# A change to a kernel

A Trainium2 kernel in raw Bass. Each change is traced through the code before it is run; then its result is given, and at the end why.

## The inputs

From the reference program:

~~~python
kernel_name = 'mk_adaln_ffn_d1_seqx_r8_3508ba'
_drawn_inputs = setup_inputs
def setup_inputs(seed: int=0):
    np.random.seed(seed)
    _w = jnp.asarray
    def _rec_inputs():
        import jax
        import jax.numpy as jnp
        _rk = jax.random.key(seed)
        x = -7.109e-05 + 0.9999 * jax.random.normal(jax.random.fold_in(_rk, 1), (32, 32, 256), jnp.float32)
        _lenS = 32 - jax.random.randint(jax.random.fold_in(_rk, 7), (32,), 0, max(1, 32 // 4) + 1, jnp.int32)
        _lenS2 = 32 - jax.random.randint(jax.random.fold_in(_rk, 8), (32,), 0, max(1, 32 // 4) + 1, jnp.int32)
        itok_B_1_198 = jax.random.randint(jax.random.fold_in(_rk, 11), (32,), 1, 199, jnp.int32)
        return (x, itok_B_1_198)
    x, itok_B_1_198 = _rec_inputs()
    def _L0_cond_setup():
        import jax, jax.numpy as jnp
        import numpy as np
        B, C, T = (128, 32, 256)
        S, D = (200, 32)
        key = jax.random.key(seed)
        k1, k2, k3 = jax.random.split(key, 3)
        x = jax.random.normal(k1, (B, C, T), dtype=jnp.float32)
        conditions = jax.random.randint(k2, (B,), 0, S, dtype=jnp.int64)
        weights = jax.random.normal(k3, (S, C, D), dtype=jnp.float32) / jnp.sqrt(jnp.float32(C))
        return {'x': x, 'conditions': conditions, 'weights': weights}
    _L0_cond_all = _L0_cond_setup()
    _L0_cond_in = {k: v for k, v in _L0_cond_all.items() if k in ('weights',)}
    del _L0_cond_all
    def _L0_ffn_setup():
        import jax, jax.numpy as jnp
        import numpy as np
        TOP_K = 4
        key = jax.random.key(seed)
        ks = jax.random.split(key, 8)
        B, S, D, E, H, HS = (2, 256, 256, 16, 128, 512)
        scaled = lambda k, shape, fan: jax.random.normal(k, shape, jnp.float32) * fan ** (-0.5)
        return {'x': jax.random.normal(ks[0], (B, S, D), jnp.float32), 'w_router': scaled(ks[1], (D, E), D), 'we1': scaled(ks[2], (E, D, H), D), 'we3': scaled(ks[3], (E, D, H), D), 'we2': scaled(ks[4], (E, H, D), H), 'ws1': scaled(ks[5], (D, HS), D), 'ws3': scaled(ks[6], (D, HS), D), 'ws2': scaled(ks[7], (HS, D), HS)}
    _L0_ffn_all = _L0_ffn_setup()
    _L0_ffn_in = {k: v for k, v in _L0_ffn_all.items() if k in ('w_router', 'we1', 'we3', 'we2', 'ws1', 'ws3', 'ws2')}
    del _L0_ffn_all
    return {'x': x, 'itok_B_1_198': itok_B_1_198, 'L0_cond_weights': _L0_cond_in['weights'], 'L0_ffn_w_router': _L0_ffn_in['w_router'], 'L0_ffn_we1': _L0_ffn_in['we1'], 'L0_ffn_we3': _L0_ffn_in['we3'], 'L0_ffn_we2': _L0_ffn_in['we2'], 'L0_ffn_ws1': _L0_ffn_in['ws1'], 'L0_ffn_ws3': _L0_ffn_in['ws3'], 'L0_ffn_ws2': _L0_ffn_in['ws2']}
def setup_inputs(seed=0):
    import zlib
    import numpy as np
    out = dict(_drawn_inputs(seed))
    spreads = {}
    factors = {}
    for name, (base, spread) in spreads.items():
        noise = np.random.default_rng([zlib.crc32(name.encode()), seed]).standard_normal(out[name].shape)
        drawn = base * np.exp(spread * noise) if base else spread * noise
        out[name] = jnp.asarray(drawn.astype(out[name].dtype))
    for name, factor in factors.items():
        out[name] = (out[name] * factor).astype(out[name].dtype)
    return out
~~~

## The kernel

This version passes the check below.

~~~python
from contextlib import ExitStack
import numpy as np
import concourse.bass as bass
from concourse import mybir
ALU = mybir.AluOpType
ACT = mybir.ActivationFunctionType
AX = mybir.AxisListType
F32 = mybir.dt.float32
F32R = mybir.dt.float32r
I32 = mybir.dt.int32
U32 = mybir.dt.uint32
P = 128
TOP_K = 4
def adaln_ffn(nc, x, itok, cond_w, w_router, we1, we3, we2, ws1, ws3, ws2, out):
    B, C, D = x.shape
    S = cond_w.shape[0]
    E, _, H = we1.shape
    HS = ws1.shape[1]
    T = B * C
    KD = D // P
    TT = T // P
    Q = P // C
    HALF = T // 2
    TH = HALF // P
    NSH = HS // H
    UNITS = NSH + E
    WC = 2 * KD * H + D
    SLOTS = 4
    assert NSH == SLOTS and E % SLOTS == 0 and H == P and HALF == 512 and TH == 4
    with ExitStack() as ctx:
        def sb(name, shape, dt=F32):
            return ctx.enter_context(nc.sbuf_tensor(name, shape, dt))
        def sem(name):
            return ctx.enter_context(nc.semaphore(name))
        acc = sb("acc", [P, TT, D])
        itok_all = sb("itok_all", [P, B], I32)
        chan = sb("chan", [P, Q])
        chan_i = sb("chan_i", [P, Q], I32)
        gather_idx = sb("gather_idx", [P, TT], I32)
        cond_g = sb("cond_g", [P, TT, C])
        cond_bd = sb("cond_bd", [P, TT, P])
        y_hi = sb("y_hi", [P, KD, T], F32R)
        y_lo = sb("y_lo", [P, KD, T], F32R)
        wr = sb("wr", [P, KD, E])
        wr_hi = sb("wr_hi", [P, KD, E], F32R)
        wr_lo = sb("wr_lo", [P, KD, E], F32R)
        w_raw = sb("w_raw", [P, SLOTS, WC])
        zeros = sb("zeros", [P, WC])
        w_hi = sb("w_hi", [P, SLOTS, WC], F32R)
        w_lo = sb("w_lo", [P, SLOTS, WC], F32R)
        sil = sb("sil", [P, 2, HALF])
        g = sb("g", [P, 2, HALF])
        g_hi = sb("g_hi", [P, 2, HALF], F32R)
        g_lo = sb("g_lo", [P, 2, HALF], F32R)
        lg = sb("lg", [P, TT, E])
        lmax = sb("lmax", [P, TT])
        prob = sb("prob", [P, TT, E])
        psumv = sb("psumv", [P, TT])
        prec = sb("prec", [P, TT])
        top_v = sb("top_v", [P, TT, 8])
        top_i = sb("top_i", [P, TT, 8], U32)
        top_f = sb("top_f", [P, TT, 8])
        top_s = sb("top_s", [P, TT])
        top_r = sb("top_r", [P, TT])
        iota_i = sb("iota_i", [P, E], I32)
        iota_e = sb("iota_e", [P, E])
        pick = sb("pick", [P, TT, E])
        mask = sb("mask", [P, TT, E])
        cw = sb("cw", [P, E, TT])
        gate_ps = [ctx.enter_context(nc.psum_tensor(f"gate_ps{h}", [P, HALF], F32)) for h in range(2)]
        up_ps = [ctx.enter_context(nc.psum_tensor(f"up_ps{h}", [P, HALF], F32)) for h in range(2)]
        down_ps = [[ctx.enter_context(nc.psum_tensor(f"down_ps{h}{j}", [P, 2, D], F32)) for j in range(2)]
                   for h in range(2)]
        y_ps = [[gate_ps[h], up_ps[h]] for h in range(2)]
        lg_ps = down_ps[1][1]
        x_in = [sem(f"x_in{h}") for h in range(2)]
        itok_in = sem("itok_in")
        wr_in = sem("wr_in")
        iota_done = sem("iota_done")
        idx_done = sem("idx_done")
        gathered = [sem(f"gathered{h}") for h in range(2)]
        bd_zero = sem("bd_zero")
        bd_done = sem("bd_done")
        cond_done = sem("cond_done")
        y_hi_done = sem("y_hi_done")
        y_lo_done = sem("y_lo_done")
        wr_hi_done = sem("wr_hi_done")
        wr_lo_done = sem("wr_lo_done")
        lg_done = sem("lg_done")
        route = sem("route")
        exp_in = sem("exp_in")
        exp_done = sem("exp_done")
        w_in = [sem(f"w_in{k}") for k in range(SLOTS)]
        w_hi_done = sem("w_hi_done")
        w_split = sem("w_split")
        gate_done = sem("gate_done")
        up_done = sem("up_done")
        silu_done = sem("silu_done")
        g_done = sem("g_done")
        g_hi_done = sem("g_hi_done")
        g_lo_done = sem("g_lo_done")
        down_done = sem("down_done")
        added = sem("added")
        out_done = sem("out_done")
        x_tiles = x.rearrange("(g q) c t -> (q c) g t", q=Q)
        out_tiles = out.rearrange("(g q) c t -> (q c) g t", q=Q)
        cond_rows = cond_w.rearrange("s c d -> (s c) d")
        def w13(w, slot, m, k):
            at = (m * KD + k) * H
            return w[:, slot, at:at + H]
        def w2(w, slot):
            return w[:, slot, 2 * KD * H:WC]
        def groups(body):
            def run(eng):
                body(eng, 0, None)
                with eng.Fori(0, E // SLOTS) as i:
                    body(eng, (i + 1) * SLOTS, i * SLOTS)
            return run
        block = ctx.enter_context(nc.Block())
        @block.sync
        def _(sp):
            for h in range(2):
                sp.dma_start(acc[:, TH * h:TH * h + TH, :], x_tiles[:, TH * h:TH * h + TH, :]).then_inc(x_in[h], 16)
            def load(eng, unit, expert):
                for k in range(SLOTS):
                    n = unit + k
                    if expert is None:
                        s1, s3 = (w.rearrange("(k p) (s h) -> s p k h", p=P, h=H)[k] for w in (ws1, ws3))
                        s2 = ws2[k * H:(k + 1) * H, :]
                    else:
                        eng.wait_ge(w_split, n - SLOTS + 1)
                        s1, s3 = (w.rearrange("e (k p) h -> e p k h", p=P)[bass.ds(expert + k, 1)]
                                  .rearrange("e p k h -> (e p) k h") for w in (we1, we3))
                        s2 = we2[bass.ds(expert + k, 1)].rearrange("e h d -> (e h) d")
                    for m, s in enumerate((s1, s3)):
                        dst = w_raw[:, k, m * KD * H:(m + 1) * KD * H].rearrange("p (k h) -> p k h", k=KD)
                        eng.dma_start(dst, s).then_inc(w_in[k], 16)
                    eng.dma_start(w2(w_raw, k), s2).then_inc(w_in[k], 16)
            groups(load)(sp)
            for h in range(2):
                for j in range(2):
                    sp.wait_ge(added, 4 * (UNITS - 1) + 2 * h + j + 1)
                    t = TH * h + 2 * j
                    sp.dma_start(out_tiles[:, t:t + 2, :], acc[:, t:t + 2, :]).then_inc(out_done, 16)
            sp.wait_ge(out_done, 16 * 4)
        @block.gpsimd
        def _(pool):
            pool.iota(chan_i[:, :], pattern=[[-C, Q]], base=0, channel_multiplier=1).then_inc(iota_done, 1)
            pool.wait_ge(iota_done, 1)
            pool.iota(iota_i[:, :], pattern=[[1, E]], base=0, channel_multiplier=0).then_inc(iota_done, 1)
            pool.wait_ge(idx_done, Q)
            for t in range(TT):
                pool.indirect_dma_start(
                    cond_g[:, t, :], None, cond_rows,
                    bass.IndirectOffsetOnAxis(ap=gather_idx[:, t:t + 1], axis=0),
                ).then_inc(gathered[t // TH], 16)
            def split(eng, unit, expert):
                for k in range(SLOTS):
                    n = unit + k
                    eng.wait_ge(w_in[k], 48 * ((unit + SLOTS) // SLOTS) if expert is None else (expert + 2 * SLOTS) * (48 // SLOTS))
                    if expert is not None:
                        eng.wait_ge(down_done, 4 * (n - SLOTS + 1))
                    eng.tensor_tensor(w_hi[:, k, :], w_raw[:, k, :], zeros[:, :], ALU.add).then_inc(w_hi_done, 1)
                    eng.wait_ge(w_hi_done, n + 1)
                    eng.tensor_tensor(w_lo[:, k, :], w_raw[:, k, :], w_hi[:, k, :].bitcast(F32), ALU.subtract).then_inc(w_split, 1)
            pool.wait_ge(bd_zero, 2)
            groups(split)(pool)
        @block.scalar
        def _(act):
            act.dma_start(itok_all[:, :], itok.rearrange("(a b) -> a b", a=1).to_broadcast((P, B))).then_inc(itok_in, 16)
            act.dma_start(wr[:, :, :], w_router.rearrange("(k p) e -> p k e", p=P)).then_inc(wr_in, 16)
            act.wait_ge(wr_in, 16)
            act.activation(wr_hi[:, :, :], wr[:, :, :], ACT.Copy).then_inc(wr_hi_done, 1)
            for h in range(2):
                act.wait_ge(cond_done, h + 1)
                for k in range(KD):
                    act.activation(y_hi[:, k, h * HALF:(h + 1) * HALF], y_ps[h][k][:, :], ACT.Copy).then_inc(y_hi_done, 1)
            act.wait_ge(exp_in, 1)
            act.activation(prob[:, :, :], lg[:, :, :], ACT.Exp).then_inc(exp_done, 1)
            def activations(eng, unit, expert):
                for k in range(SLOTS):
                    for h in range(2):
                        s = (unit + k) * 2 + h
                        first = expert is None and k == 0
                        eng.wait_ge(gate_done, s + 1)
                        if not first:
                            eng.wait_ge(g_done, s - 1)
                        eng.activation(sil[:, h, :], gate_ps[h][:, :], ACT.Silu).then_inc(silu_done, 1)
                        eng.wait_ge(g_done, s + 1)
                        if not first:
                            eng.wait_ge(down_done, 2 * (s - 1))
                        eng.activation(g_hi[:, h, :], g[:, h, :], ACT.Copy).then_inc(g_hi_done, 1)
            groups(activations)(act)
        @block.vector
        def _(dve):
            dve.memset(cond_bd[:, :, :], 0.0).then_inc(bd_zero, 1)
            dve.memset(zeros[:, :], 0.0).then_inc(bd_zero, 1)
            dve.wait_ge(iota_done, 2)
            dve.tensor_copy(chan[:, :], chan_i[:, :]).then_inc(route, 1)
            dve.tensor_copy(iota_e[:, :], iota_i[:, :]).then_inc(route, 1)
            dve.wait_ge(route, 2)
            dve.wait_ge(itok_in, 16)
            for q in range(Q):
                r = slice(q * C, (q + 1) * C)
                dve.tensor_scalar(gather_idx[r, :], itok_all[r, q::Q], float(C), chan[r, q:q + 1], ALU.mult, ALU.add).then_inc(idx_done, 1)
            dve.wait_ge(wr_hi_done, 1)
            dve.tensor_tensor(wr_lo[:, :, :], wr[:, :, :], wr_hi[:, :, :].bitcast(F32), ALU.subtract).then_inc(wr_lo_done, 1)
            dve.wait_ge(bd_zero, 1)
            for h in range(2):
                dve.wait_ge(gathered[h], 16 * TH)
                for q in range(Q):
                    r = slice(q * C, (q + 1) * C)
                    t = slice(TH * h, TH * h + TH)
                    dve.tensor_copy(cond_bd[r, t, r], cond_g[r, t, :]).then_inc(bd_done, 1)
            for h in range(2):
                for k in range(KD):
                    dve.wait_ge(y_hi_done, KD * h + k + 1)
                    r = slice(h * HALF, (h + 1) * HALF)
                    dve.tensor_tensor(y_lo[:, k, r], y_ps[h][k][:, :], y_hi[:, k, r].bitcast(F32), ALU.subtract).then_inc(y_lo_done, 1)
            done = [2]
            def chain(ins):
                done[0] += 1
                ins.then_inc(route, 1)
                dve.wait_ge(route, done[0])
            def over_e(v):
                return v.rearrange("p (t a) -> p t a", a=1).to_broadcast((P, TT, E))
            dve.wait_ge(lg_done, 1)
            lg_v = lg_ps[:, 0, 0:TT * E].rearrange("p (t e) -> p t e", e=E)
            chain(dve.tensor_reduce(lmax[:, :], lg_v, AX.X, ALU.max))
            dve.tensor_tensor(lg[:, :, :], lg_v, over_e(lmax[:, :]), ALU.subtract).then_inc(exp_in, 1)
            dve.wait_ge(exp_done, 1)
            chain(dve.tensor_reduce(psumv[:, :], prob[:, :, :], AX.X, ALU.add))
            chain(dve.reciprocal(prec[:, :], psumv[:, :]))
            chain(dve.tensor_tensor(prob[:, :, :], prob[:, :, :], over_e(prec[:, :]), ALU.mult))
            for t in range(TT):
                chain(dve.max(top_v[:, t, :], prob[:, t, :]))
                chain(dve.max_index(top_i[:, t, :], top_v[:, t, :], prob[:, t, :]))
            chain(dve.tensor_copy(top_f[:, :, :], top_i[:, :, :]))
            chain(dve.tensor_reduce(top_s[:, :], top_v[:, :, 0:TOP_K], AX.X, ALU.add))
            chain(dve.reciprocal(top_r[:, :], top_s[:, :]))
            chain(dve.tensor_scalar(top_r[:, :], top_r[:, :], TOP_K / (TOP_K + 1.0), None, ALU.mult))
            iota_v = iota_e[:, :].rearrange("p (a e) -> p a e", a=1).to_broadcast((P, TT, E))
            for k in range(TOP_K):
                to = mask if k == 0 else pick
                chain(dve.tensor_tensor(to[:, :, :], iota_v, over_e(top_f[:, :, k]), ALU.is_equal))
                if k:
                    chain(dve.tensor_tensor(mask[:, :, :], mask[:, :, :], pick[:, :, :], ALU.add))
            chain(dve.tensor_tensor(mask[:, :, :], mask[:, :, :], prob[:, :, :], ALU.mult))
            chain(dve.tensor_tensor(cw[:, :, :].rearrange("p e t -> p t e"), mask[:, :, :], over_e(top_r[:, :]), ALU.mult))
            def add(eng, unit, expert, k, h):
                s = (unit + k) * 2 + h
                for j in range(2):
                    eng.wait_ge(down_done, 2 * s + j + 1)
                    for i in range(2):
                        t = TH * h + 2 * j + i
                        scale = 1.0 / (TOP_K + 1) if expert is None else \
                            cw[:, bass.ds(expert + k, 1), t:t + 1].rearrange("p a b -> p (a b)")
                        ins = eng.scalar_tensor_tensor(out=acc[:, t, :], in0=down_ps[h][j][:, i, :], scalar=scale,
                                                       in1=acc[:, t, :], op0=ALU.mult, op1=ALU.add)
                    ins.then_inc(added, 1)
            def gates(eng, unit, expert):
                for k in range(SLOTS):
                    for h in range(2):
                        s = (unit + k) * 2 + h
                        first = expert is None and k == 0
                        eng.wait_ge(silu_done, s + 1)
                        eng.wait_ge(up_done, s + 1)
                        if not first:
                            eng.wait_ge(g_hi_done, s - 1)
                            eng.wait_ge(g_lo_done, s - 1)
                        eng.tensor_tensor(g[:, h, :], sil[:, h, :], up_ps[h][:, :], ALU.mult).then_inc(g_done, 1)
                        eng.wait_ge(g_hi_done, s + 1)
                        if not first:
                            eng.wait_ge(down_done, 2 * (s - 1))
                        eng.tensor_tensor(g_lo[:, h, :], g[:, h, :], g_hi[:, h, :].bitcast(F32), ALU.subtract).then_inc(g_lo_done, 1)
                        add(eng, unit, expert, k, h)
            groups(gates)(dve)
        @block.tensor
        def _(pe):
            for h in range(2):
                pe.wait_ge(x_in[h], 16)
                pe.wait_ge(bd_done, Q * (h + 1))
                for t in range(TH * h, TH * h + TH):
                    for k in range(KD):
                        c = (t % TH) * P
                        last = pe.matmul(y_ps[h][k][:, c:c + P], acc[:, t, k * P:(k + 1) * P], cond_bd[:, t, :],
                                         start=True, stop=True)
                last.then_inc(cond_done, 1)
            pe.wait_ge(wr_hi_done, 1)
            pe.wait_ge(wr_lo_done, 1)
            pe.wait_ge(y_hi_done, 2 * KD)
            pe.wait_ge(y_lo_done, 2 * KD)
            for t in range(TT):
                for n, (a, b) in enumerate([(y_hi, wr_hi), (y_lo, wr_hi), (y_hi, wr_lo)]):
                    for k in range(KD):
                        last = pe.matmul(lg_ps[:, 0, t * E:(t + 1) * E], a[:, k, t * P:(t + 1) * P], b[:, k, :],
                                         start=(n == 0 and k == 0), stop=(n == 2 and k == KD - 1))
            last.then_inc(lg_done, 1)
            pairs = [(w_hi, y_hi), (w_hi, y_lo), (w_lo, y_hi)]
            def down(eng, unit, k, h, first):
                s = (unit + k) * 2 + h
                eng.wait_ge(g_hi_done, s + 1)
                eng.wait_ge(g_lo_done, s + 1)
                for j in range(2):
                    if not first:
                        eng.wait_ge(added, 2 * (s - 2) + j + 1)
                    for i in range(2):
                        c = (2 * j + i) * P
                        for n, (a, b) in enumerate([(g_hi, w_hi), (g_hi, w_lo), (g_lo, w_hi)]):
                            last = eng.matmul(down_ps[h][j][:, i, :], a[:, h, c:c + P], w2(b, k), start=(n == 0), stop=(n == 2))
                    last.then_inc(down_done, 1)
            def products(eng, unit, expert):
                for k in range(SLOTS):
                    eng.wait_ge(w_split, unit + k + 1)
                    for h in range(2):
                        s = (unit + k) * 2 + h
                        first = expert is None and k == 0
                        for m, (ps, free, ready) in enumerate([(gate_ps, silu_done, gate_done), (up_ps, g_done, up_done)]):
                            if not first:
                                eng.wait_ge(free, s - 1)
                            n = 0
                            for kd in range(KD):
                                for a, b in pairs:
                                    last = eng.matmul(ps[h][:, :], w13(a, k, m, kd), b[:, kd, h * HALF:(h + 1) * HALF],
                                                      start=(n == 0), stop=(n == 3 * KD - 1))
                                    n += 1
                            last.then_inc(ready, 1)
                        down(eng, unit, k, h, first)
            groups(products)(pe)
    return nc
_INS = ["x", "itok_B_1_198", "L0_cond_weights", "L0_ffn_w_router", "L0_ffn_we1", "L0_ffn_we3", "L0_ffn_we2",
        "L0_ffn_ws1", "L0_ffn_ws3", "L0_ffn_ws2"]
def kernel(**inputs):
    import concourse.bacc as bacc
    from concourse.bass_utils import run_bass_kernel_spmd
    nc = bacc.Bacc("TRN2", target_bir_lowering=False, num_devices=1)
    arrays, args = {}, []
    for name in _INS:
        a = np.ascontiguousarray(inputs[name])
        arrays[f"in_{name}"] = a
        args.append(nc.dram_tensor(f"in_{name}", a.shape, mybir.dt.from_np(a.dtype), kind="ExternalInput").ap())
    out = nc.dram_tensor("out", inputs["x"].shape, F32, kind="ExternalOutput").ap()
    adaln_ffn(nc, *args, out)
    return run_bass_kernel_spmd(nc, [arrays], core_ids=[0]).results[0]["out"]
~~~

## The check

Each version is built for the chip and then run in the instruction-level simulator with its race detector on. The run must end, and the outputs must be finite and agree with the reference within bounds. A version can fail by a data race, a semaphore race, a deadlock, NaN or inf, wrong values, a read of memory that it has not written, or a refusal by the build. The simulator fills memory that was never written with NaN and refuses most reads of bytes that still belong to an earlier tile.

## Change 1, to the kernel above

~~~diff
--- before.py
+++ after.py
@@ -26,6 +26,8 @@
     UNITS = NSH + E
     WC = 2 * KD * H + D
     SLOTS = 4
+    EXP_STEP = 3
+    LEAD = 2
     assert NSH == SLOTS and E % SLOTS == 0 and H == P and HALF == 512 and TH == 4
     with ExitStack() as ctx:
         def sb(name, shape, dt=F32):
@@ -66,7 +68,7 @@
         iota_e = sb("iota_e", [P, E])
         pick = sb("pick", [P, TT, E])
         mask = sb("mask", [P, TT, E])
-        cw = sb("cw", [P, E, TT])
+        cw = sb("cw", [P, UNITS, TT])
         gate_ps = [ctx.enter_context(nc.psum_tensor(f"gate_ps{h}", [P, HALF], F32)) for h in range(2)]
         up_ps = [ctx.enter_context(nc.psum_tensor(f"up_ps{h}", [P, HALF], F32)) for h in range(2)]
         down_ps = [[ctx.enter_context(nc.psum_tensor(f"down_ps{h}{j}", [P, 2, D], F32)) for j in range(2)]
@@ -91,6 +93,8 @@
         exp_in = sem("exp_in")
         exp_done = sem("exp_done")
         w_in = [sem(f"w_in{k}") for k in range(SLOTS)]
+        lead_hi = sem("lead_hi")
+        lead_split = sem("lead_split")
         w_hi_done = sem("w_hi_done")
         w_split = sem("w_split")
         gate_done = sem("gate_done")
@@ -155,14 +159,17 @@
                     bass.IndirectOffsetOnAxis(ap=gather_idx[:, t:t + 1], axis=0),
                 ).then_inc(gathered[t // TH], 16)
             def split(eng, unit, expert):
-                for k in range(SLOTS):
+                for k in range(LEAD if expert is None else 0, SLOTS):
                     n = unit + k
                     eng.wait_ge(w_in[k], 48 * ((unit + SLOTS) // SLOTS) if expert is None else (expert + 2 * SLOTS) * (48 // SLOTS))
                     if expert is not None:
                         eng.wait_ge(down_done, 4 * (n - SLOTS + 1))
-                    eng.tensor_tensor(w_hi[:, k, :], w_raw[:, k, :], zeros[:, :], ALU.add).then_inc(w_hi_done, 1)
+                    lead = LEAD if expert is None and k == LEAD else 0
+                    if lead:
+                        eng.wait_ge(lead_split, LEAD)
+                    eng.tensor_tensor(w_hi[:, k, :], w_raw[:, k, :], zeros[:, :], ALU.add).then_inc(w_hi_done, 1 + lead)
                     eng.wait_ge(w_hi_done, n + 1)
-                    eng.tensor_tensor(w_lo[:, k, :], w_raw[:, k, :], w_hi[:, k, :].bitcast(F32), ALU.subtract).then_inc(w_split, 1)
+                    eng.tensor_tensor(w_lo[:, k, :], w_raw[:, k, :], w_hi[:, k, :].bitcast(F32), ALU.subtract).then_inc(w_split, 1 + lead)
             pool.wait_ge(bd_zero, 2)
             groups(split)(pool)
         @block.scalar
@@ -171,17 +178,24 @@
             act.dma_start(wr[:, :, :], w_router.rearrange("(k p) e -> p k e", p=P)).then_inc(wr_in, 16)
             act.wait_ge(wr_in, 16)
             act.activation(wr_hi[:, :, :], wr[:, :, :], ACT.Copy).then_inc(wr_hi_done, 1)
-            for h in range(2):
+            for k in range(LEAD):
+                act.wait_ge(w_in[k], 48)
+                act.activation(w_hi[:, k, :], w_raw[:, k, :], ACT.Copy).then_inc(lead_hi, 1)
+            def round_y(h):
                 act.wait_ge(cond_done, h + 1)
                 for k in range(KD):
                     act.activation(y_hi[:, k, h * HALF:(h + 1) * HALF], y_ps[h][k][:, :], ACT.Copy).then_inc(y_hi_done, 1)
-            act.wait_ge(exp_in, 1)
-            act.activation(prob[:, :, :], lg[:, :, :], ACT.Exp).then_inc(exp_done, 1)
+            round_y(0)
             def activations(eng, unit, expert):
                 for k in range(SLOTS):
                     for h in range(2):
                         s = (unit + k) * 2 + h
                         first = expert is None and k == 0
+                        if expert is None and s == 1:
+                            round_y(1)
+                        if expert is None and s == EXP_STEP:
+                            eng.wait_ge(exp_in, 1)
+                            eng.activation(prob[:, :, :], lg[:, :, :], ACT.Exp).then_inc(exp_done, 1)
                         eng.wait_ge(gate_done, s + 1)
                         if not first:
                             eng.wait_ge(g_done, s - 1)
@@ -193,8 +207,6 @@
             groups(activations)(act)
         @block.vector
         def _(dve):
-            dve.memset(cond_bd[:, :, :], 0.0).then_inc(bd_zero, 1)
-            dve.memset(zeros[:, :], 0.0).then_inc(bd_zero, 1)
             dve.wait_ge(iota_done, 2)
             dve.tensor_copy(chan[:, :], chan_i[:, :]).then_inc(route, 1)
             dve.tensor_copy(iota_e[:, :], iota_i[:, :]).then_inc(route, 1)
@@ -203,20 +215,32 @@
             for q in range(Q):
                 r = slice(q * C, (q + 1) * C)
                 dve.tensor_scalar(gather_idx[r, :], itok_all[r, q::Q], float(C), chan[r, q:q + 1], ALU.mult, ALU.add).then_inc(idx_done, 1)
+            dve.memset(cond_bd[:, :, :], 0.0).then_inc(bd_zero, 1)
+            dve.memset(zeros[:, :], 0.0).then_inc(bd_zero, 1)
+            dve.memset(cw[:, 0:NSH, :], 1.0 / (TOP_K + 1)).then_inc(bd_zero, 1)
             dve.wait_ge(wr_hi_done, 1)
             dve.tensor_tensor(wr_lo[:, :, :], wr[:, :, :], wr_hi[:, :, :].bitcast(F32), ALU.subtract).then_inc(wr_lo_done, 1)
-            dve.wait_ge(bd_zero, 1)
-            for h in range(2):
+            dve.wait_ge(bd_zero, 3)
+            def block_diagonal(h):
                 dve.wait_ge(gathered[h], 16 * TH)
                 for q in range(Q):
                     r = slice(q * C, (q + 1) * C)
                     t = slice(TH * h, TH * h + TH)
                     dve.tensor_copy(cond_bd[r, t, r], cond_g[r, t, :]).then_inc(bd_done, 1)
-            for h in range(2):
+            def rest_of_y(h):
                 for k in range(KD):
                     dve.wait_ge(y_hi_done, KD * h + k + 1)
                     r = slice(h * HALF, (h + 1) * HALF)
                     dve.tensor_tensor(y_lo[:, k, r], y_ps[h][k][:, :], y_hi[:, k, r].bitcast(F32), ALU.subtract).then_inc(y_lo_done, 1)
+            def rest_of_lead(k):
+                dve.wait_ge(lead_hi, k + 1)
+                dve.tensor_tensor(w_lo[:, k, :], w_raw[:, k, :], w_hi[:, k, :].bitcast(F32), ALU.subtract).then_inc(lead_split, 1)
+            rest_of_lead(0)
+            block_diagonal(0)
+            rest_of_y(0)
+            block_diagonal(1)
+            rest_of_lead(1)
+            rest_of_y(1)
             done = [2]
             def chain(ins):
                 done[0] += 1
@@ -224,37 +248,50 @@
                 dve.wait_ge(route, done[0])
             def over_e(v):
                 return v.rearrange("p (t a) -> p t a", a=1).to_broadcast((P, TT, E))
-            dve.wait_ge(lg_done, 1)
             lg_v = lg_ps[:, 0, 0:TT * E].rearrange("p (t e) -> p t e", e=E)
-            chain(dve.tensor_reduce(lmax[:, :], lg_v, AX.X, ALU.max))
-            dve.tensor_tensor(lg[:, :, :], lg_v, over_e(lmax[:, :]), ALU.subtract).then_inc(exp_in, 1)
-            dve.wait_ge(exp_done, 1)
-            chain(dve.tensor_reduce(psumv[:, :], prob[:, :, :], AX.X, ALU.add))
-            chain(dve.reciprocal(prec[:, :], psumv[:, :]))
-            chain(dve.tensor_tensor(prob[:, :, :], prob[:, :, :], over_e(prec[:, :]), ALU.mult))
-            for t in range(TT):
-                chain(dve.max(top_v[:, t, :], prob[:, t, :]))
-                chain(dve.max_index(top_i[:, t, :], top_v[:, t, :], prob[:, t, :]))
-            chain(dve.tensor_copy(top_f[:, :, :], top_i[:, :, :]))
-            chain(dve.tensor_reduce(top_s[:, :], top_v[:, :, 0:TOP_K], AX.X, ALU.add))
-            chain(dve.reciprocal(top_r[:, :], top_s[:, :]))
-            chain(dve.tensor_scalar(top_r[:, :], top_r[:, :], TOP_K / (TOP_K + 1.0), None, ALU.mult))
             iota_v = iota_e[:, :].rearrange("p (a e) -> p a e", a=1).to_broadcast((P, TT, E))
-            for k in range(TOP_K):
-                to = mask if k == 0 else pick
-                chain(dve.tensor_tensor(to[:, :, :], iota_v, over_e(top_f[:, :, k]), ALU.is_equal))
-                if k:
-                    chain(dve.tensor_tensor(mask[:, :, :], mask[:, :, :], pick[:, :, :], ALU.add))
-            chain(dve.tensor_tensor(mask[:, :, :], mask[:, :, :], prob[:, :, :], ALU.mult))
-            chain(dve.tensor_tensor(cw[:, :, :].rearrange("p e t -> p t e"), mask[:, :, :], over_e(top_r[:, :]), ALU.mult))
-            def add(eng, unit, expert, k, h):
-                s = (unit + k) * 2 + h
+            def routing_logits():
+                dve.wait_ge(lg_done, 1)
+                chain(dve.tensor_reduce(lmax[:, :], lg_v, AX.X, ALU.max))
+                dve.tensor_tensor(lg[:, :, :], lg_v, over_e(lmax[:, :]), ALU.subtract).then_inc(exp_in, 1)
+            def routing_softmax():
+                dve.wait_ge(exp_done, 1)
+                chain(dve.tensor_reduce(psumv[:, :], prob[:, :, :], AX.X, ALU.add))
+                chain(dve.reciprocal(prec[:, :], psumv[:, :]))
+                chain(dve.tensor_tensor(prob[:, :, :], prob[:, :, :], over_e(prec[:, :]), ALU.mult))
+            def routing_top(tiles):
+                for t in tiles:
+                    dve.max(top_v[:, t, :], prob[:, t, :]).then_inc(route, 1)
+                done[0] += len(tiles)
+                dve.wait_ge(route, done[0])
+                for t in tiles:
+                    dve.max_index(top_i[:, t, :], top_v[:, t, :], prob[:, t, :]).then_inc(route, 1)
+                done[0] += len(tiles)
+                dve.wait_ge(route, done[0])
+            def routing_masks():
+                chain(dve.tensor_copy(top_f[:, :, :], top_i[:, :, :]))
+                for k in range(TOP_K):
+                    to = mask if k == 0 else pick
+                    chain(dve.tensor_tensor(to[:, :, :], iota_v, over_e(top_f[:, :, k]), ALU.is_equal))
+                    if k:
+                        chain(dve.tensor_tensor(mask[:, :, :], mask[:, :, :], pick[:, :, :], ALU.add))
+            def routing_weights():
+                chain(dve.tensor_reduce(top_s[:, :], top_v[:, :, 0:TOP_K], AX.X, ALU.add))
+                chain(dve.reciprocal(top_r[:, :], top_s[:, :]))
+                chain(dve.tensor_scalar(top_r[:, :], top_r[:, :], TOP_K / (TOP_K + 1.0), None, ALU.mult))
+                chain(dve.tensor_tensor(mask[:, :, :], mask[:, :, :], prob[:, :, :], ALU.mult))
+                chain(dve.tensor_tensor(cw[:, NSH:UNITS, :].rearrange("p e t -> p t e"), mask[:, :, :], over_e(top_r[:, :]), ALU.mult))
+            routing = {1: routing_logits, EXP_STEP: routing_softmax,
+                       EXP_STEP + 1: lambda: routing_top(range(TH)),
+                       EXP_STEP + 2: lambda: routing_top(range(TH, TT)),
+                       EXP_STEP + 3: routing_masks, EXP_STEP + 4: routing_weights}
+            def add(eng, n, h):
+                s = n * 2 + h
                 for j in range(2):
                     eng.wait_ge(down_done, 2 * s + j + 1)
                     for i in range(2):
                         t = TH * h + 2 * j + i
-                        scale = 1.0 / (TOP_K + 1) if expert is None else \
-                            cw[:, bass.ds(expert + k, 1), t:t + 1].rearrange("p a b -> p (a b)")
+                        scale = cw[:, bass.ds(n, 1), t:t + 1].rearrange("p a b -> p (a b)")
                         ins = eng.scalar_tensor_tensor(out=acc[:, t, :], in0=down_ps[h][j][:, i, :], scalar=scale,
                                                        in1=acc[:, t, :], op0=ALU.mult, op1=ALU.add)
                     ins.then_inc(added, 1)
@@ -262,22 +299,28 @@
                 for k in range(SLOTS):
                     for h in range(2):
                         s = (unit + k) * 2 + h
-                        first = expert is None and k == 0
+                        static = expert is None
                         eng.wait_ge(silu_done, s + 1)
                         eng.wait_ge(up_done, s + 1)
-                        if not first:
+                        if not static or k > 0:
                             eng.wait_ge(g_hi_done, s - 1)
                             eng.wait_ge(g_lo_done, s - 1)
                         eng.tensor_tensor(g[:, h, :], sil[:, h, :], up_ps[h][:, :], ALU.mult).then_inc(g_done, 1)
                         eng.wait_ge(g_hi_done, s + 1)
-                        if not first:
+                        if not static or k > 0:
                             eng.wait_ge(down_done, 2 * (s - 1))
                         eng.tensor_tensor(g_lo[:, h, :], g[:, h, :], g_hi[:, h, :].bitcast(F32), ALU.subtract).then_inc(g_lo_done, 1)
-                        add(eng, unit, expert, k, h)
+                        if h:
+                            add(eng, unit + k, 0)
+                        elif k or not static:
+                            add(eng, unit + k - 1, 1)
+                        if static and s in routing:
+                            routing[s]()
             groups(gates)(dve)
+            add(dve, UNITS - 1, 1)
         @block.tensor
         def _(pe):
-            for h in range(2):
+            def condition(h):
                 pe.wait_ge(x_in[h], 16)
                 pe.wait_ge(bd_done, Q * (h + 1))
                 for t in range(TH * h, TH * h + TH):
@@ -286,19 +329,17 @@
                         last = pe.matmul(y_ps[h][k][:, c:c + P], acc[:, t, k * P:(k + 1) * P], cond_bd[:, t, :],
                                          start=True, stop=True)
                 last.then_inc(cond_done, 1)
-            pe.wait_ge(wr_hi_done, 1)
-            pe.wait_ge(wr_lo_done, 1)
-            pe.wait_ge(y_hi_done, 2 * KD)
-            pe.wait_ge(y_lo_done, 2 * KD)
-            for t in range(TT):
-                for n, (a, b) in enumerate([(y_hi, wr_hi), (y_lo, wr_hi), (y_hi, wr_lo)]):
-                    for k in range(KD):
-                        last = pe.matmul(lg_ps[:, 0, t * E:(t + 1) * E], a[:, k, t * P:(t + 1) * P], b[:, k, :],
-                                         start=(n == 0 and k == 0), stop=(n == 2 and k == KD - 1))
-            last.then_inc(lg_done, 1)
-            pairs = [(w_hi, y_hi), (w_hi, y_lo), (w_lo, y_hi)]
-            def down(eng, unit, k, h, first):
-                s = (unit + k) * 2 + h
+            def logits():
+                pe.wait_ge(wr_hi_done, 1)
+                pe.wait_ge(wr_lo_done, 1)
+                for t in range(TT):
+                    for n, (a, b) in enumerate([(y_hi, wr_hi), (y_lo, wr_hi), (y_hi, wr_lo)]):
+                        for k in range(KD):
+                            last = pe.matmul(lg_ps[:, 0, t * E:(t + 1) * E], a[:, k, t * P:(t + 1) * P], b[:, k, :],
+                                             start=(n == 0 and k == 0), stop=(n == 2 and k == KD - 1))
+                last.then_inc(lg_done, 1)
+            def down(eng, n, k, h, first):
+                s = n * 2 + h
                 eng.wait_ge(g_hi_done, s + 1)
                 eng.wait_ge(g_lo_done, s + 1)
                 for j in range(2):
@@ -306,27 +347,41 @@
                         eng.wait_ge(added, 2 * (s - 2) + j + 1)
                     for i in range(2):
                         c = (2 * j + i) * P
-                        for n, (a, b) in enumerate([(g_hi, w_hi), (g_hi, w_lo), (g_lo, w_hi)]):
-                            last = eng.matmul(down_ps[h][j][:, i, :], a[:, h, c:c + P], w2(b, k), start=(n == 0), stop=(n == 2))
+                        for m, (a, b) in enumerate([(g_hi, w_hi), (g_hi, w_lo), (g_lo, w_hi)]):
+                            last = eng.matmul(down_ps[h][j][:, i, :], a[:, h, c:c + P], w2(b, k), start=(m == 0), stop=(m == 2))
                     last.then_inc(down_done, 1)
             def products(eng, unit, expert):
                 for k in range(SLOTS):
-                    eng.wait_ge(w_split, unit + k + 1)
+                    static = expert is None
+                    if static and k < LEAD:
+                        eng.wait_ge(lead_split, k + 1)
+                    else:
+                        eng.wait_ge(w_split, unit + k + 1)
                     for h in range(2):
                         s = (unit + k) * 2 + h
-                        first = expert is None and k == 0
+                        first = static and k == 0
+                        if first:
+                            condition(h)
+                            eng.wait_ge(y_hi_done, KD * (h + 1))
+                            eng.wait_ge(y_lo_done, KD * (h + 1))
+                        if static and s == 1:
+                            logits()
                         for m, (ps, free, ready) in enumerate([(gate_ps, silu_done, gate_done), (up_ps, g_done, up_done)]):
                             if not first:
                                 eng.wait_ge(free, s - 1)
                             n = 0
                             for kd in range(KD):
-                                for a, b in pairs:
+                                for a, b in [(w_hi, y_hi), (w_hi, y_lo), (w_lo, y_hi)]:
                                     last = eng.matmul(ps[h][:, :], w13(a, k, m, kd), b[:, kd, h * HALF:(h + 1) * HALF],
                                                       start=(n == 0), stop=(n == 3 * KD - 1))
                                     n += 1
                             last.then_inc(ready, 1)
-                        down(eng, unit, k, h, first)
+                        if h:
+                            down(eng, unit + k, k, 0, first)
+                        elif k or not static:
+                            down(eng, unit + k - 1, (k - 1) % SLOTS, 1, static and k == 1)
             groups(products)(pe)
+            down(pe, UNITS - 1, SLOTS - 1, 1, False)
     return nc
 _INS = ["x", "itok_B_1_198", "L0_cond_weights", "L0_ffn_w_router", "L0_ffn_we1", "L0_ffn_we3", "L0_ffn_we2",
         "L0_ffn_ws1", "L0_ffn_ws3", "L0_ffn_ws2"]
~~~

### Trace

1. The diff, hunk by hunk.
   - Constants `EXP_STEP = 3` and `LEAD = 2`; `cw` grows from 16 to 20 units (4*8*4 = 128 B more per partition); new semaphores `lead_hi`, `lead_split`.
   - Pool `split`: static slots 0 and 1 are skipped. Slot 2 waits `lead_split` and increments `w_hi_done` and `w_split` by 3.
   - Scalar: `w_hi` slots 0 and 1 are made here. `round_y(0)` comes before the groups, `round_y(1)` inside them at s == 1, Exp at s == 3.
   - Vector prelude: memsets move, `cw[:, 0:NSH, :]` is filled, and `block_diagonal`, `rest_of_y` and `rest_of_lead` are interleaved.
   - Vector groups: routing is spread over s = 1, 3..7; `add` lags one step, with a tail call.
   - Tensor: `condition(h)` and `logits()` move into the first products; `down` lags one step, with a tail call.

2. Lead split counts. ACT waits `w_in[k]` at 48, which is three loads of 16, then writes `w_hi[:, k, :]` and increments `lead_hi`. DVE waits `lead_hi` at k+1 and writes `w_lo`. Pool at k = 2 waits `lead_split` at 2, adds 3 to `w_hi_done`, and waits n+1 = 3. `w_split` then goes 0, 3, 4. Can the load of unit 4 overwrite `w_raw` slot 0 early? It waits `w_split` at 1, reached only by the jump to 3, which follows `lead_split` at 2 and hence both lead reads of `w_raw`. That closes it. An increment of 3 on a compute instruction is not the usual 1 that the Trainium skill states; whether the builder refuses 3 is not shown.

3. Memsets. `bd_zero` now reaches 3. Pool waits for 2, which the second memset (`zeros`) gives, as VectorE is strict FIFO by the Trainium skill. DVE waits `bd_zero` at 3 before `block_diagonal` and before any `cw` read. `gather_idx` does not depend on these memsets. Closed.

4. PE, first trips. PE waits `lead_split` at 1, given by `rest_of_lead(0)`. At s = 0, `condition(0)` waits `x_in[0]` and `bd_done` at Q = 4, given by `block_diagonal(0)`. Its result goes to `y_ps[0]`, which is `gate_ps[0]` and `up_ps[0]`. PE then waits `y_hi_done` at 2 and `y_lo_done` at 2. `round_y(0)` on ACT and `rest_of_y(0)` on DVE give these. The s = 0 products overwrite the two banks after both readers finish, and `gate_done` and `up_done` reach 1. At k = 0, h = 0 no `down` is issued. PE goes on to `condition(1)`, which waits `bd_done` at 8 from `block_diagonal(1)`, and `cond_done` reaches 2. PE then waits `y_hi_done` at 4.

5. ACT, first trips. After `round_y(0)`, `y_hi_done` is 2. `activations` starts with s = 0: the test `s == 1` is false; `eng.wait_ge(gate_done, s + 1)` passes at 1; Silu runs and `silu_done` is 1. Next comes `eng.wait_ge(g_done, s + 1)`, a wait for `g_done` at 1. Only after that come g_hi for s = 0 and the trip s = 1, whose first action is `round_y(1)`. So the third `y_hi_done` increment lies behind `g_done` at 1 on this queue.

6. DVE, first trips. The prelude order is `rest_of_lead(0)`, `block_diagonal(0)`, `rest_of_y(0)`, `block_diagonal(1)`, `rest_of_lead(1)`, `rest_of_y(1)`. Does the last call need anything from inside ACT's groups? `dve.wait_ge(y_hi_done, KD * h + k + 1)` with h = 1, k = 0, KD = 2 is a wait for 3. The sole incrementer is `round_y`, and its first call supplies only 2. The sole source of `g_done` is `eng.tensor_tensor(g[:, h, :], ...).then_inc(g_done, 1)` in `gates`, and `groups(gates)(dve)` stands after `rest_of_y(1)`.
   - ACT holds at `g_done` >= 1, value 0, needing DVE past `rest_of_y(1)`.
   - DVE holds at `y_hi_done` >= 3, value 2, needing ACT past s = 0.
   - The cycle has no outside release: PE increments neither semaphore and is itself held at `y_hi_done` >= 4.

7. Recheck for another path. `rest_of_y(1)` is called plainly, not deferred as the `routing` entries are. `round_y(1)` has one call site, guarded by `expert is None and s == 1`. Static s takes 0, 1, 2..7, and the loop body is in program order per engine. In the old code both halves were rounded before `groups(activations)`, so the wait for 3 was met there. The cycle does not depend on timing.

8. Routing bank. `lg_ps = down_ps[1][1]`. At k = 1, h = 0 PE would issue `down` for s = 1 with `first` true, so no `added` wait; its waits are `g_hi_done` and `g_lo_done` at 2. DVE increments `g_lo_done` to 2 before `add(eng, unit + k, 0)` and `routing[1]`, which reads `lg_ps`. PE's earlier waits there, `silu_done` and `g_done` at 1, do not cover that read either. The j = 1 matmuls would write columns 0..255 of the bank while columns 0..127 may still be read. That is an unordered pair, but it lies past the point at which all three engines stop.

9. Steady state. A middle trip s = 10: `down` for s = 9 follows the products of s = 10, and DVE's `add` for s = 9 follows g_lo of s = 10. g_hi at s = 10 waits `down_done` at 18, complete after `down` for s = 8. Pool for unit n = 5 waits `down_done` at 8, meaning units 0 and 1 are fully read. For the last, s = 39, both tail calls supply `down_done` 80 and `added` 80, and the output waits at most 4*19 + 4 = 80. These counts balance, and in the order traced here each wait is met by work issued ahead of it, so the lag itself adds no cycle.

10. Weighing. The ACT/DVE cycle at `g_done` 1 against `y_hi_done` 3 is certain on every schedule and comes at the first static step. The unordered read of `lg_ps` against `down` for s = 1 is real in the text but would come later and is never executed. The increment of 3 is a small residual risk of a refusal. The forecast is a deadlock.

Verdict before the run: it deadlocks (chance of passing: 2 in 100).

### Result

The version deadlocked.

~~~text
DeadlockException: Deadlock detected!
simulate(): machine quiescent with 13 timeline(s) still parked — deadlock:
  Core 0: ACT waits for DVE, DVE waits for ACT.
  The program has branches, so an instruction said to be still to come may never run.
  Core 0: ACT is stuck at I-247 (Activation, kernel.py:206): g_done (Sem130) is 0 and must be >= 1. DVE I-447 (TensorTensor, kernel.py:308) would add 1, but comes 3 instructions after I-442, where DVE is stuck; 15 more instructions would add to it.
  Core 0: DVE is stuck at I-442 (TensorTensor, kernel.py:234): y_hi_done (Sem111) is 2 and must be >= 3. ACT I-249 (Activation, kernel.py:187) would add 1, but comes 1 instruction after I-247, where
~~~

## Trying a fix

Step 6 found it: ACT I-247 is stuck with g_done 0 below 1, DVE I-442 with y_hi_done 2 below 3. The repair defers rest_of_y(1) behind g of s = 0, keeping ACT's overlap. Step 8's lg_ps pair is ordered too, by PE waiting for exp_in.

~~~diff
--- before.py
+++ after.py
@@ -241,5 +241,4 @@
             block_diagonal(1)
             rest_of_lead(1)
-            rest_of_y(1)
             done = [2]
             def chain(ins):
@@ -282,5 +281,5 @@
                 chain(dve.tensor_tensor(mask[:, :, :], mask[:, :, :], prob[:, :, :], ALU.mult))
                 chain(dve.tensor_tensor(cw[:, NSH:UNITS, :].rearrange("p e t -> p t e"), mask[:, :, :], over_e(top_r[:, :]), ALU.mult))
-            routing = {1: routing_logits, EXP_STEP: routing_softmax,
+            routing = {0: lambda: rest_of_y(1), 1: routing_logits, EXP_STEP: routing_softmax,
                        EXP_STEP + 1: lambda: routing_top(range(TH)),
                        EXP_STEP + 2: lambda: routing_top(range(TH, TT)),
@@ -380,4 +379,6 @@
                             down(eng, unit + k, k, 0, first)
                         elif k or not static:
+                            if static and k == 1:
+                                eng.wait_ge(exp_in, 1)
                             down(eng, unit + k - 1, (k - 1) % SLOTS, 1, static and k == 1)
             groups(products)(pe)
~~~

At s = 0 DVE now raises g_done before it needs y_hi_done at 3, so ACT reaches round_y(1). PE meets y_lo_done at 4 before overwriting gate_ps[1] and up_ps[1]. The exp_in wait follows the down for s = 0 that DVE's add needs, so it closes no new cycle. The main risk is a race hidden later, for example around the jumps of 3; the traced counts balance, so a pass is likely. Chance of passing: 88 in 100.

The patched version passed the check.

The run confirms that the build and the simulator accept the patched version; it was not run on a chip. Both faults are cured by the code, though no run tested the `exp_in` wait alone. That wait also holds the j = 0 matmuls, whose bank `lg_ps` does not share; it could stand before j = 1 only. Calling `round_y(1)` before `groups(activations)(act)` would also break the cycle, but gives up the change's interleaving on ACT.

## Why change 1 failed

The deciding rule comes from the code: each engine runs its own stream in order, so two waits that each need an increment behind the other never end. In the first kernel both halves were rounded on ACT before `groups(activations)(act)`, which protected the wait in `rest_of_y`. A chip would hang as well (not run); the Trainium skill's page on debugging hangs names unsatisfiable semaphore waits as a cause.

The trace in hindsight. The forecast was right. Steps 5 and 6 decided it, and step 7 confirmed the single call site.

Step 8 has one false count: "The j = 1 matmuls would write columns 0..255". With i = 0 and 1 they write 0..511; the overlap with the logits' columns 0..127 stands. The unordered pair that the step names is real by the code but was never reached in the failing run. In the patched version `eng.wait_ge(exp_in, 1)` holds the s = 1 `down` until both DVE reads of `lg_v` are done.

The doubt in steps 2 and 10 about an increment of 3 is settled for the build and the simulator by the patched version, which keeps it; for the chip it stays open.

To carry over. When one engine's producer call moves inside a pipelined loop, check that the consumer's wait on the other engine does not stay ahead of the loop that releases that producer. When matmuls into a bank also used for other results are moved or delayed, check that they wait for the last reader of those results.
